# A change to a kernel

A Trainium2 kernel in Tile for eight cores. Each change is traced through the code before it is run; then its result is given, and at the end why.

## The inputs

From the reference program:

~~~python
kernel_name = 'mk_metaformer_d1_conv_nhwc512_r4_15d77f'
_drawn_inputs = setup_float32
def setup_float32(seed: int=0):
    np.random.seed(seed)
    _w = jnp.asarray
    def _rec_inputs():
        import jax
        import jax.numpy as jnp
        _gk = jax.random.key(0)
        x = -0.000125 + 0.9999 * jax.random.normal(jax.random.fold_in(_gk, 1), (16, 16, 16, 128), jnp.float32)
        return x
    x = _rec_inputs()
    def _L0_conv_setup():
        import jax, jax.numpy as jnp
        import numpy as np
        GROUPS = 8
        STRIDES = (1, 1)
        DILATION = (1, 1)
        key = jax.random.key(0)
        k1, k2, k3 = jax.random.split(key, 3)
        inputs = jax.random.normal(k1, (16, 16, 16, 128), dtype=jnp.float32)
        kernel = jax.random.normal(k2, (3, 3, 128 // GROUPS, 128), dtype=jnp.float32) * 0.05
        bias = jax.random.normal(k3, (128,), dtype=jnp.float32) * 0.05
        return {'inputs': inputs, 'kernel': kernel, 'bias': bias}
    _L0_conv_all = _L0_conv_setup()
    _L0_conv_in = {k: v for k, v in _L0_conv_all.items() if k in ('kernel', 'bias')}
    del _L0_conv_all
    def _L0_ffn_setup():
        import jax, jax.numpy as jnp
        import numpy as np
        B, S, D, H, E, K = (2, 512, 128, 256, 8, 2)
        def _moe(x, router_w, w_gate, w_up, w_down):
            bsz, seq, d = x.shape
            flat = x.reshape(-1, d)
            logits = flat @ router_w.T
            topk_vals, topk_idx = jax.lax.top_k(logits, K)
            topk_w = jax.nn.softmax(topk_vals, axis=-1)
            s = flat.shape[0]
            dense_w = jnp.zeros((s, E), dtype=flat.dtype).at[jnp.arange(s)[:, None], topk_idx].add(topk_w)
            g = jnp.einsum('sd,edh->esh', flat, w_gate)
            u = jnp.einsum('sd,edh->esh', flat, w_up)
            y = jnp.einsum('esh,ehd->esd', jax.nn.silu(g) * u, w_down)
            out = jnp.einsum('esd,se->sd', y, dense_w)
            return out.reshape(bsz, seq, d)
        key = jax.random.key(0)
        k1, k2, k3, k4, k5 = jax.random.split(key, 5)
        return {'x': jax.random.normal(k1, (B, S, D), dtype=jnp.float32), 'router_w': jax.random.normal(k2, (E, D), dtype=jnp.float32) * D ** (-0.5), 'w_gate': jax.random.normal(k3, (E, D, H), dtype=jnp.float32) * D ** (-0.5), 'w_up': jax.random.normal(k4, (E, D, H), dtype=jnp.float32) * D ** (-0.5), 'w_down': jax.random.normal(k5, (E, H, D), dtype=jnp.float32) * H ** (-0.5)}
    _L0_ffn_all = _L0_ffn_setup()
    _L0_ffn_in = {k: v for k, v in _L0_ffn_all.items() if k in ('router_w', 'w_gate', 'w_up', 'w_down')}
    del _L0_ffn_all
    return {'x': x, 'L0_conv_kernel': _L0_conv_in['kernel'], 'L0_conv_bias': _L0_conv_in['bias'], 'L0_ffn_router_w': _L0_ffn_in['router_w'], 'L0_ffn_w_gate': _L0_ffn_in['w_gate'], 'L0_ffn_w_up': _L0_ffn_in['w_up'], 'L0_ffn_w_down': _L0_ffn_in['w_down']}
def setup_float32(seed=0):
    import zlib
    import numpy as np
    out = dict(_drawn_inputs(seed))
    spreads = {}
    factors = {}
    for name, (base, spread) in spreads.items():
        noise = np.random.default_rng([zlib.crc32(name.encode()), seed]).standard_normal(out[name].shape)
        drawn = base * np.exp(spread * noise) if base else spread * noise
        out[name] = jnp.asarray(drawn.astype(out[name].dtype))
    for name, factor in factors.items():
        out[name] = (out[name] * factor).astype(out[name].dtype)
    return out
def setup_inputs():
    return {k: jnp.asarray(v).astype(jnp.bfloat16) for k, v in setup_float32(0).items()}
~~~

## The kernel

This version passes the check below.

~~~python
import concourse.bass as bass
from concourse import mybir
from concourse.libnrt import (
    PhysicalAddress,
    get_dma_mask_from_physical,
    logical_to_physical_core_id,
)
BF = mybir.dt.bfloat16
F32 = mybir.dt.float32
ACT = mybir.ActivationFunctionType
ALU = mybir.AluOpType
ENG = mybir.EngineType
NE = 8
NT = 4
NWARM = 10
PRE = (3,)
def input_shard_spec():
    return {"x": (("core_a", "core_b", "hbm"), None, None, None)}
def kernel(tc, ins, outs):
    nc = tc.nc
    x, ck, cb = ins["x"], ins["L0_conv_kernel"], ins["L0_conv_bias"]
    rw, wg, wu, wd = (
        ins["L0_ffn_router_w"],
        ins["L0_ffn_w_gate"],
        ins["L0_ffn_w_up"],
        ins["L0_ffn_w_down"],
    )
    out = outs[0]
    with (
        tc.sbuf_pool(name="const", bufs=1) as const,
        tc.sbuf_pool(name="ffn", bufs=5) as ffn,
        tc.psum_pool(name="pm", bufs=1) as pm,
        tc.psum_pool(name="pg", bufs=2) as pg,
        tc.psum_pool(name="pu", bufs=2) as pu,
        tc.psum_pool(name="po", bufs=2) as po,
        tc.psum_pool(name="pl", bufs=1) as pl,
        tc.manual_schedule(engines={ENG.PE, ENG.DVE, ENG.Activation, ENG.Pool}),
    ):
        recv = [nc.dram_tensor(f"recv{i}", [8, 128, 128], BF) for i in range(NT)]
        res = [const.tile([128, 128], BF, name=f"res{i}") for i in range(NT)]
        kst = const.tile([128, 9, 128], BF, name="kst")
        warm = const.tile([128, 256], BF, name="warm")
        xs = [const.tile([128, 2, 128], BF, name=f"xs{b}") for b in range(2)]
        xv = x.rearrange("b (t h) w c -> b (h w) t c", t=2)
        nc.vector.memset(kst[:, 0:5], 0.0)
        nc.gpsimd.memset(kst[:, 5:9], 0.0)
        nc.vector.memset(warm[:], 0.0)
        nc.sync.dma_start(out=xs[0][:, 0], in_=xv[0][:, 0])
        nc.sync.dma_start(out=xs[0][:, 1], in_=xv[0][:, 1])
        nc.scalar.dma_start(out=kst[0:16], in_=ck.rearrange("kh kw i o -> i (kh kw) o"))
        nc.sync.dma_start(out=xs[1][:], in_=xv[1])
        bias = const.tile([128, 128], BF, name="bias")
        nc.sync.dma_start(out=bias[:], in_=cb[:].partition_broadcast(128))
        rwT = const.tile([128, NE], BF, name="rwT")
        wgs = const.tile([128, NE, 256], BF, name="wgs")
        wus = const.tile([128, NE, 256], BF, name="wus")
        wds = const.tile([128, NE, 2, 128], BF, name="wds")
        wgv, wuv = wg.rearrange("e d h -> d e h"), wu.rearrange("e d h -> d e h")
        wdv = wd.rearrange("e (p c) d -> p e c d", c=2)
        nc.sync.dma_start(out=wgs[:, 0:2], in_=wgv[:, 0:2])
        with nc.allow_non_contiguous_dma("small transposed router load"):
            nc.sync.dma_start(out=rwT[:], in_=rw.rearrange("e d -> d e"))
        nc.sync.dma_start(out=wgs[:, 2:4], in_=wgv[:, 2:4])
        nc.sync.dma_start(out=wus[:, 0:4], in_=wuv[:, 0:4])
        nc.sync.dma_start(out=wds[:, 0:4], in_=wdv[:, 0:4])
        nc.sync.dma_start(out=wgs[:, 4:8], in_=wgv[:, 4:8])
        nc.sync.dma_start(out=wus[:, 4:8], in_=wuv[:, 4:8])
        nc.sync.dma_start(out=wds[:, 4:8], in_=wdv[:, 4:8])
        ident = const.tile([128, 128], BF, name="ident")
        avg = const.tile([128, 128], BF, name="avg")
        zsel = const.tile([128, 240], BF, name="zsel")
        shl = const.tile([128, 8, 16], BF, name="shl")
        shr = const.tile([128, 8, 16], BF, name="shr")
        xpad = [[const.tile([128, 288], BF, name=f"xpad{b}_{kw}") for kw in range(3)] for b in range(2)]
        eps1 = const.tile([128, 1], F32, name="eps1")
        eps2 = const.tile([128, 1], F32, name="eps2")
        scr = const.tile([128, 1], F32, name="scr")
        mhalf = const.tile([128, NT, 1], F32, name="mhalf")
        nc.vector.memset(eps1[:], 1e-6)
        nc.vector.memset(eps2[:], 1e-5)
        nc.vector.memset(mhalf[:], -0.5)
        nc.vector.memset(avg[:], 1.0 / 128)
        for b in range(2):
            for kw in range(3):
                nc.vector.memset(xpad[b][kw][:, 0:16], 0.0)
                nc.vector.memset(xpad[b][kw][:, 272:288], 0.0)
        nc.gpsimd.memset(zsel[:], 0.0)
        nc.gpsimd.affine_select(out=zsel[:], in_=zsel[:], compare_op=ALU.not_equal, fill=1.0,
                                base=112, pattern=[[-1, 240]], channel_multiplier=1)
        nc.gpsimd.memset(ident[:], 0.0)
        nc.gpsimd.affine_select(out=ident[:], in_=ident[:], compare_op=ALU.not_equal, fill=1.0,
                                base=0, pattern=[[-1, 128]], channel_multiplier=1)
        nc.gpsimd.memset(shl[:], 0.0)
        nc.gpsimd.memset(shr[:], 0.0)
        nc.gpsimd.affine_select(out=shl[:, :, 1:16], in_=shl[:, :, 1:16], compare_op=ALU.not_equal, fill=1.0,
                                base=0, pattern=[[-16, 8], [-1, 15]], channel_multiplier=1)
        nc.gpsimd.affine_select(out=shr[:, :, 0:15], in_=shr[:, :, 0:15], compare_op=ALU.not_equal, fill=1.0,
                                base=-1, pattern=[[-16, 8], [-1, 15]], channel_multiplier=1)
        perm = [shl[:].rearrange("p h w -> p (h w)"), ident[:], shr[:].rearrange("p h w -> p (h w)")]
        wps = pg.tile([128, 256], F32, name="wps", tag="pg")
        def warmup(n, cols=256):
            for _ in range(n):
                nc.tensor.matmul(wps[:, 0:cols], lhsT=warm[:, 0:128], rhs=warm[:, 0:cols], start=True, stop=True)
        kbd = const.tile([128, 9, 128], BF, name="kbd")
        def build_kernel():
            pools = [(po, "po"), (po, "po"), (pu, "pu")]
            for r, (pool, tag) in enumerate(pools):
                kps = pool.tile([128, 3, 128], F32, name=f"kps{r}", tag=tag)
                for g in range(8):
                    nc.tensor.matmul(kps[:, :, 16 * g : 16 * g + 16], lhsT=zsel[:, 112 - 16 * g : 240 - 16 * g],
                                     rhs=kst[:, 3 * r : 3 * r + 3, 16 * g : 16 * g + 16], start=True, stop=True)
                nc.scalar.copy(kbd[:, 3 * r : 3 * r + 3], kps[:])
        def small(name, n=1):
            return const.tile([128, n], F32, name=name)
        rs1 = [const.tile([128, 2, 1], F32, name=f"rs1_{b}") for b in range(2)]
        xh = [const.tile([128, 2, 128], BF, name=f"xh{b}") for b in range(2)]
        def ln1_stats(b):
            st = const.tile([128, 2, 6], F32, name=f"st1_{b}")
            mv = const.tile([128, 2, 2], F32, name=f"mv1_{b}")
            sd = const.tile([128, 2, 1], F32, name=f"sd1_{b}")
            for t in range(2):
                nc.vector.bn_stats(out=st[:, t], in_=xs[b][:, t])
            return mv, sd, st
        def ln1_aggr(b, mv, sd, st):
            for t in range(2):
                nc.vector.bn_aggr(out=mv[:, t], in_=st[:, t])
        def ln1_sqrt(mv, sd, st):
            nc.scalar.activation(sd[:], mv[:, :, 1:2], ACT.Sqrt, bias=eps1[:])
        def ln1_norm(b, mv, sd, st, eng):
            rs = rs1[b]
            for t in range(2):
                eng.tensor_scalar(out=xh[b][:, t], in0=xs[b][:, t], scalar1=mv[:, t, 0:1],
                                        scalar2=rs[:, t, 0:1], op0=ALU.subtract, op1=ALU.mult)
        def transposes(b):
            pts = {kw: pool.tile([128, 256], BF, name=f"pt{kw}", tag=tag)
                   for kw, pool, tag in ((1, pm, "pm"), (0, pg, "pg"), (2, pu, "pu"))}
            for kw in (1, 0, 2):
                for t in range(2):
                    nc.tensor.transpose(pts[kw][:, 128 * t : 128 * t + 128], xh[b][:, t], perm[kw])
            return pts
        def xpad_copy(b, pts, kw, copy):
            copy(xpad[b][kw][:, 16:272], pts[kw][:])
        tt = [const.tile([128, 128], F32, name=f"tt{i}") for i in range(NT)]
        th = [const.tile([128, 128], BF, name=f"th{i}") for i in range(NT)]
        thT = [const.tile([128, 128], BF, name=f"thT{i}") for i in range(NT)]
        ths = [const.tile([128, NE, 128], BF, name=f"ths{i}") for i in range(NT)]
        wdg = [const.tile([128, NE, 128], BF, name=f"wdg{i}") for i in range(NT)]
        def conv(i, pool, tag):
            b, t = divmod(i, 2)
            cps = pool.tile([128, 128], F32, name="cps", tag=tag)
            nc.tensor.matmul(cps[:], lhsT=avg[:], rhs=bias[:], start=True, stop=False)
            ks = [(kh, kw) for kw in (1, 0, 2) for kh in range(3)]
            for kh, kw in ks:
                r0 = 8 * t + kh
                nc.tensor.matmul(cps[:], lhsT=xpad[b][kw][:, 16 * r0 : 16 * r0 + 128],
                                 rhs=kbd[:, 3 * kh + kw], start=False, stop=((kh, kw) == ks[-1]))
            return cps
        def residual(i, cps):
            b, t = divmod(i, 2)
            nc.vector.scalar_tensor_tensor(out=tt[i][:], in0=cps[:], scalar=0.0, in1=xs[b][:, t],
                                           op0=ALU.max, op1=ALU.add)
        mv2 = const.tile([128, NT, 2], F32, name="mv2")
        rs2 = const.tile([128, NT, 1], F32, name="rs2")
        def ln2_stats(i):
            st = small(f"st2_{i}", 6)
            nc.vector.bn_stats(out=st[:], in_=tt[i][:])
            return st
        def ln2_aggr(i, st):
            nc.vector.bn_aggr(out=mv2[:, i], in_=st[:])
        def ln2_sqrt(i):
            nc.scalar.activation(rs2[:, i], mv2[:, i, 1:2], ACT.Sqrt, bias=eps2[:])
        def ln2_pow(lo, hi):
            nc.gpsimd.tensor_scalar(out=rs2[:, lo:hi], in0=mv2[:, lo:hi, 1:2], scalar1=1e-5, scalar2=None, op0=ALU.add)
            nc.gpsimd.tensor_tensor(out=rs2[:, lo:hi], in0=rs2[:, lo:hi], in1=mhalf[:, lo:hi], op=ALU.pow)
        def ln2_norm(i, eng):
            eng.tensor_scalar(out=th[i][:], in0=tt[i][:], scalar1=mv2[:, i, 0:1],
                              scalar2=rs2[:, i, 0:1], op0=ALU.subtract, op1=ALU.mult)
        def tok_t(i, copy):
            pt2 = pm.tile([128, 128], BF, name="pt2", tag="pm")
            nc.tensor.transpose(pt2[:], th[i][:], ident[:])
            copy(thT[i][:], pt2[:])
        def logits(i, pool=pl, tag="lg"):
            lg = pool.tile([128, NE], F32, name="lg", tag=tag)
            nc.tensor.matmul(lg[:], lhsT=thT[i][:], rhs=rwT[:], start=True, stop=True)
            return lg
        def route(i, lg):
            top, nsm, mk = small(f"top{i}", 8), small(f"nsm{i}"), small(f"mk{i}", NE)
            nc.vector.max(out=top[:], in_=lg[:])
            nc.vector.tensor_scalar(out=mk[:], in0=lg[:], scalar1=top[:, 1:2], scalar2=0.5,
                                    op0=ALU.is_ge, op1=ALU.mult)
            nc.vector.tensor_scalar(out=nsm[:], in0=top[:, 0:1], scalar1=top[:, 1:2], scalar2=-0.5,
                                    op0=ALU.add, op1=ALU.mult)
            return nsm, mk
        def tanh(i, lg, nsm):
            tz = small(f"tz{i}", NE)
            nc.scalar.activation(tz[:], lg[:], ACT.Tanh, bias=nsm[:])
            return tz
        def weights(i, tz, mk):
            w = const.tile([128, NE], BF, name=f"w{i}")
            nc.vector.scalar_tensor_tensor(out=w[:], in0=tz[:], scalar=1.0, in1=mk[:],
                                           op0=ALU.add, op1=ALU.mult)
            return w
        def diag(i, w, step):
            for e in range(0, NE, step):
                nc.gpsimd.affine_select(
                    out=wdg[i][:, e : e + step], in_=w[:, e : e + step].unsqueeze(2).broadcast_to([128, step, 128]),
                    compare_op=ALU.is_equal, fill=0.0, base=0, pattern=[[0, step], [-1, 128]], channel_multiplier=1)
        def scaled(i, e, n, copy):
            sp = pm.tile([128, 4, 128], F32, name="sp", tag="pm")
            for j in range(n):
                nc.tensor.matmul(sp[:, j], lhsT=th[i][:], rhs=wdg[i][:, e + j], start=True, stop=True)
            copy(ths[i][:, e : e + n], sp[:, 0:n])
        ysb = [const.tile([128, NE, 128], BF, name=f"ysb{i}") for i in range(2)]
        ops, gq, uq, hq, yq = {}, {}, {}, {}, {}
        def gate(s):
            i, p = divmod(s, 4)
            gps = pg.tile([128, 2, 2, 128], F32, name="gps", tag="pg")
            for j in range(2):
                for c in range(2):
                    nc.tensor.matmul(gps[:, j, c], lhsT=wgs[:, 2 * p + j, c::2], rhs=thT[i][:], start=True, stop=True)
            sg = ffn.tile([128, 2, 2, 128], BF, name="sg")
            nc.scalar.activation(sg[:], gps[:], ACT.Silu)
            gq[s] = sg
        def up(s):
            i, p = divmod(s, 4)
            ups = pu.tile([128, 2, 2, 128], F32, name="ups", tag="pu")
            for j in range(2):
                e = 2 * p + j
                rhs = ths[i][:, e] if i in PRE else thT[i][:]
                for c in range(2):
                    nc.tensor.matmul(ups[:, j, c], lhsT=wus[:, e, c::2], rhs=rhs, start=True, stop=True)
            uq[s] = ups
        def hid(s):
            h = ffn.tile([128, 2, 2, 128], BF, name="h")
            nc.vector.tensor_tensor(out=h[:], in0=gq.pop(s)[:], in1=uq.pop(s)[:], op=ALU.mult)
            hq[s] = h
        def down(s, copy=nc.scalar.copy):
            i, p = divmod(s, 4)
            h = hq.pop(s)
            if i not in PRE:
                if p % 2 == 0:
                    yq[p // 2] = po.tile([128, 4, 128], F32, name="yps", tag="po")
                for j in range(2):
                    for c in range(2):
                        nc.tensor.matmul(yq[p // 2][:, 2 * (p % 2) + j], lhsT=h[:, j, c], rhs=wds[:, 2 * p + j, c],
                                         start=(c == 0), stop=(c == 1))
                if p % 2 and copy:
                    copy(ysb[i % 2][:, 2 * p - 2 : 2 * p + 2], yq[p // 2][:])
                return
            if p == 0:
                ops[i] = po.tile([128, 128], F32, name="ops", tag="po")
            for j in range(2):
                for c in range(2):
                    nc.tensor.matmul(ops[i][:], lhsT=h[:, j, c], rhs=wds[:, 2 * p + j, c],
                                     start=(p == 0 and j == 0 and c == 0), stop=(p == 3 and j == 1 and c == 1))
        def combine(i, lo, hi):
            if lo == 0:
                ops[i] = po.tile([128, 128], F32, name="ops", tag="po")
            for e in range(lo, hi):
                nc.tensor.matmul(ops[i][:], lhsT=wdg[i][:, e], rhs=ysb[i % 2][:, e], start=(e == 0), stop=(e == NE - 1))
        def final(i):
            nc.vector.tensor_tensor(out=res[i][:], in0=tt[i][:], in1=ops[i][:], op=ALU.add)
        vcopy, acopy = nc.vector.tensor_copy, nc.scalar.copy
        ov = out.rearrange("(r b) (t h) w c -> (h w) r (b t) c", b=2, t=2)
        od = out.rearrange("(r b) (t h) w c -> r (b t) (h w c)", b=2, t=2)
        def exchange(cc, i):
            for arm in tc.SwitchCoreId([ENG.Pool, ENG.SP], n=128):
                rank = arm.logical % 8
                if rank == 0:
                    if i == 0:
                        cc.wait_entry_barrier(synchronizes=[r[:, :, :] for r in recv])
                    nc.sync.dma_start(out=ov[:, 0, i], in_=res[i][:])
                    inc = sum(
                        get_dma_mask_from_physical(
                            logical_to_physical_core_id(arm.logical + r), arm.pa.phys
                        ).bit_count()
                        for r in range(1, 8)
                    )
                    cc.wait_inc(cc.sems[i], inc, acquire=[recv[i][1:8]])
                    nc.sync.dma_start(out=od[1:8, i], in_=recv[i][1:8].rearrange("r p c -> r (p c)"))
                else:
                    dst = PhysicalAddress.from_phys(
                        logical_to_physical_core_id(arm.logical - rank), node_id=arm.node_id_4
                    )
                    cc.remote_dma(
                        recv[i][rank], res[i][:], remote_sem=cc.sems[i],
                        pid=dst.pnc, routing_id=dst.rid,
                        dma_engine_mask=get_dma_mask_from_physical(arm.pa.phys, dst.phys),
                    )
        with tc.collective(replica_groups=[list(range(8))], shared_outs=[r[:, :, :] for r in recv], sems=NT) as cc:
            warmup(NWARM)
            dve, pool = nc.vector, nc.gpsimd
            n0 = ln1_stats(0)
            ln1_aggr(0, *n0)
            ln1_sqrt(*n0)
            build_kernel()
            nc.vector.reciprocal(rs1[0][:], n0[1][:])
            ln1_norm(0, *n0, dve)
            pt = transposes(0)
            n1 = ln1_stats(1)
            warmup(2, 128)
            xpad_copy(0, pt, 1, vcopy)
            xpad_copy(0, pt, 0, acopy)
            xpad_copy(0, pt, 2, vcopy)
            ln1_aggr(1, *n1)
            ln1_sqrt(*n1)
            c0 = conv(0, po, "po")
            residual(0, c0)
            nc.vector.reciprocal(rs1[1][:], n1[1][:])
            st0 = ln2_stats(0)
            ln2_aggr(0, st0)
            ln2_sqrt(0)
            ln1_norm(1, *n1, dve)
            c1 = conv(1, pl, "lg")
            pt = transposes(1)
            nc.scalar.activation(scr[:], eps1[:], ACT.Silu)
            nc.vector.reciprocal(rs2[:, 0], rs2[:, 0])
            ln2_norm(0, dve)
            xpad_copy(1, pt, 1, vcopy)
            tok_t(0, vcopy)
            xpad_copy(1, pt, 0, acopy)
            xpad_copy(1, pt, 2, vcopy)
            residual(1, c1)
            st1 = ln2_stats(1)
            ln2_aggr(1, st1)
            ln2_pow(1, 2)
            gate(0)
            up(0)
            lgs, rts, tzs, ws = {}, {}, {}, {}
            lgs[0] = logits(0)
            gate(1)
            c2 = conv(2, po, "po")
            up(1)
            hid(0)
            ln2_norm(1, dve)
            residual(2, c2)
            gate(2)
            c3 = conv(3, po, "po")
            tok_t(1, acopy)
            hid(1)
            st2 = ln2_stats(2)
            residual(3, c3)
            ln2_aggr(2, st2)
            ln2_pow(2, 3)
            st3 = ln2_stats(3)
            for s in range(2, 15):
                gate(s + 1)
                if s in (3, 5, 7, 8):
                    i = {3: 0, 5: 1, 7: 2, 8: 3}[s]
                    rts[i] = route(i, lgs[i])
                if s == 4:
                    ln2_norm(2, dve)
                up(s)
                if s in (5, 6):
                    tok_t({5: 2, 6: 3}[s], acopy)
                hid(s)
                if s == 2:
                    ln2_aggr(3, st3)
                    ln2_pow(3, 4)
                    ln2_norm(3, pool)
                if s < 14:
                    down(s - 2)
                if s in (3, 5, 7, 8):
                    i = {3: 0, 5: 1, 7: 2, 8: 3}[s]
                    tzs[i] = tanh(i, lgs[i], rts[i][0])
                    diag(i, weights(i, tzs[i], rts[i][1]), 4)
                if s in (4, 6):
                    i = {4: 1, 6: 2}[s]
                    lgs[i] = logits(i)
                if s == 7:
                    lgs[3] = logits(3, pm, "pm")
                if s in (6, 10, 14):
                    combine({6: 0, 10: 1, 14: 2}[s], 0, 4)
                if s in (10, 11):
                    scaled(3, 4 * s - 40, 4, acopy)
                if s in (7, 11):
                    combine({7: 0, 11: 1}[s], 4, 8)
                if s in (7, 11):
                    final({7: 0, 11: 1}[s])
                if s == 9:
                    exchange(cc, 0)
                if s == 12:
                    exchange(cc, 1)
            up(15)
            combine(2, 4, 8)
            hid(15)
            final(2)
            exchange(cc, 2)
            for s in range(12, 16):
                down(s)
            final(3)
            exchange(cc, 3)
~~~

## The check

Each version is built for the chip and then run in the instruction-level simulator with its race detector on. The run must end, and the outputs must be finite and agree with the reference within bounds. A version can fail by a data race, a semaphore race, a deadlock, NaN or inf, wrong values, a read of memory that it has not written, or a refusal by the build. The simulator fills memory that was never written with NaN and refuses most reads of bytes that still belong to an earlier tile. Tile gives a tile its slot at its first write; tiles of one tag take their slots in the order in which the code first writes them, while other ready work may be reordered; a deadlock over slots is found when the kernel is built.

## Change 1, to the kernel above

~~~diff
--- before.py
+++ after.py
@@ -126,9 +126,9 @@
                 nc.vector.bn_aggr(out=mv[:, t], in_=st[:, t])
         def ln1_sqrt(mv, sd, st):
             nc.scalar.activation(sd[:], mv[:, :, 1:2], ACT.Sqrt, bias=eps1[:])
-        def ln1_norm(b, mv, sd, st, eng):
+        def ln1_norm(b, mv, sd, st, eng, ts=(0, 1)):
             rs = rs1[b]
-            for t in range(2):
+            for t in ts:
                 eng.tensor_scalar(out=xh[b][:, t], in0=xs[b][:, t], scalar1=mv[:, t, 0:1],
                                         scalar2=rs[:, t, 0:1], op0=ALU.subtract, op1=ALU.mult)
         def transposes(b):
@@ -300,91 +300,92 @@
             n1 = ln1_stats(1)
             warmup(2, 128)
             xpad_copy(0, pt, 1, vcopy)
+            ln1_aggr(1, *n1)
             xpad_copy(0, pt, 0, acopy)
+            ln1_sqrt(*n1)
             xpad_copy(0, pt, 2, vcopy)
-            ln1_aggr(1, *n1)
-            ln1_sqrt(*n1)
             c0 = conv(0, po, "po")
+            nc.vector.reciprocal(rs1[1][:], n1[1][:])
+            ln1_norm(1, *n1, dve, (0,))
             residual(0, c0)
-            nc.vector.reciprocal(rs1[1][:], n1[1][:])
+            ln1_norm(1, *n1, dve, (1,))
             st0 = ln2_stats(0)
             ln2_aggr(0, st0)
             ln2_sqrt(0)
-            ln1_norm(1, *n1, dve)
             c1 = conv(1, pl, "lg")
             pt = transposes(1)
+            xpad_copy(1, pt, 1, vcopy)
+            xpad_copy(1, pt, 0, acopy)
+            xpad_copy(1, pt, 2, acopy)
             nc.scalar.activation(scr[:], eps1[:], ACT.Silu)
             nc.vector.reciprocal(rs2[:, 0], rs2[:, 0])
             ln2_norm(0, dve)
-            xpad_copy(1, pt, 1, vcopy)
+            c2 = conv(2, po, "po")
+            residual(1, c1)
             tok_t(0, vcopy)
-            xpad_copy(1, pt, 0, acopy)
-            xpad_copy(1, pt, 2, vcopy)
-            residual(1, c1)
+            c3 = conv(3, po, "po")
             st1 = ln2_stats(1)
+            residual(2, c2)
             ln2_aggr(1, st1)
             ln2_pow(1, 2)
             gate(0)
             up(0)
+            residual(3, c3)
+            st2 = ln2_stats(2)
+            st3 = ln2_stats(3)
+            ln2_aggr(2, st2)
+            ln2_aggr(3, st3)
+            ln2_pow(2, 4)
             lgs, rts, tzs, ws = {}, {}, {}, {}
             lgs[0] = logits(0)
             gate(1)
-            c2 = conv(2, po, "po")
             up(1)
             hid(0)
             ln2_norm(1, dve)
-            residual(2, c2)
             gate(2)
-            c3 = conv(3, po, "po")
             tok_t(1, acopy)
             hid(1)
-            st2 = ln2_stats(2)
-            residual(3, c3)
-            ln2_aggr(2, st2)
-            ln2_pow(2, 3)
-            st3 = ln2_stats(3)
+            ln2_norm(2, pool)
+            ln2_norm(3, pool)
             for s in range(2, 15):
                 gate(s + 1)
-                if s in (3, 5, 7, 8):
-                    i = {3: 0, 5: 1, 7: 2, 8: 3}[s]
+                if s in (3, 5, 6, 8):
+                    i = {3: 0, 5: 1, 6: 2, 8: 3}[s]
                     rts[i] = route(i, lgs[i])
-                if s == 4:
-                    ln2_norm(2, dve)
                 up(s)
-                if s in (5, 6):
-                    tok_t({5: 2, 6: 3}[s], acopy)
+                if s in (4, 6):
+                    tok_t({4: 2, 6: 3}[s], acopy)
                 hid(s)
-                if s == 2:
-                    ln2_aggr(3, st3)
-                    ln2_pow(3, 4)
-                    ln2_norm(3, pool)
-                if s < 14:
+                if s < 12:
                     down(s - 2)
-                if s in (3, 5, 7, 8):
-                    i = {3: 0, 5: 1, 7: 2, 8: 3}[s]
+                if s == 12:
+                    down(10)
+                    combine(2, 0, 4)
+                    down(11)
+                if s in (3, 5, 6, 8):
+                    i = {3: 0, 5: 1, 6: 2, 8: 3}[s]
                     tzs[i] = tanh(i, lgs[i], rts[i][0])
                     diag(i, weights(i, tzs[i], rts[i][1]), 4)
-                if s in (4, 6):
-                    i = {4: 1, 6: 2}[s]
-                    lgs[i] = logits(i)
+                if s == 4:
+                    lgs[1] = logits(1)
+                if s == 5:
+                    lgs[2] = logits(2, pm, "pm")
                 if s == 7:
-                    lgs[3] = logits(3, pm, "pm")
-                if s in (6, 10, 14):
-                    combine({6: 0, 10: 1, 14: 2}[s], 0, 4)
-                if s in (10, 11):
-                    scaled(3, 4 * s - 40, 4, acopy)
-                if s in (7, 11):
-                    combine({7: 0, 11: 1}[s], 4, 8)
-                if s in (7, 11):
-                    final({7: 0, 11: 1}[s])
+                    lgs[3] = logits(3)
+                if s in (6, 10):
+                    combine({6: 0, 10: 1}[s], 0, 4)
+                if s in (9, 10):
+                    scaled(3, 4 * s - 36, 4, acopy)
+                if s in (7, 11, 13):
+                    combine({7: 0, 11: 1, 13: 2}[s], 4, 8)
+                if s in (7, 11, 13):
+                    final({7: 0, 11: 1, 13: 2}[s])
                 if s == 9:
                     exchange(cc, 0)
                 if s == 12:
                     exchange(cc, 1)
             up(15)
-            combine(2, 4, 8)
             hid(15)
-            final(2)
             exchange(cc, 2)
             for s in range(12, 16):
                 down(s)
~~~

### Trace

1. The diff, hunk by hunk:
 - `ln1_norm` gains `ts=(0, 1)`; the loop runs over `ts` and touches `xh[b]`.
 - `ln1_aggr(1)`/`ln1_sqrt` move in among the batch-0 `xpad_copy` calls: `mv1_1`, `sd1_1`, `xpad0_*`.
 - Reciprocal and `ln1_norm(1)` go around `residual(0, c0)`, split by `ts`.
 - `xpad_copy(1, ...)` moves before the Silu preload; kw=2 goes from DVE to ACT.
 - `conv(2)`/`conv(3)` (tag "po") and residuals 1, 2, 3 move earlier; LN2 of 2 and 3 becomes one `ln2_pow(2, 4)`, with both norms on Pool.
 - Loop: route/tanh/diag of 2 move from s=7 to s=6; `tok_t(2)` from 5 to 4; `logits(2)` goes to s=5 under tag "pm"; `logits(3)` goes back to "lg".
 - `down` keeps s-2 up to s=11, and s=12 does 10 and 11 with `combine(2, 0, 4)` between; `combine(2, 4, 8)` and `final(2)` go to s=13; `scaled` goes to s=9, 10.

2. LN1. Does every `ts` get written? `(0,)` and then `(1,)` together write `xh[1][:, 0]` and `xh[1][:, 1]` before `transposes(1)`. `rs1[1]` is written by the reciprocal just ahead, and that reads `n1[1]`, the `sd` tile written by `ln1_sqrt(*n1)`. `mv` comes from `ln1_aggr(1, *n1)`, now one line earlier than its reader. Producers are all first.

3. Convolution inputs. `conv(2)` and `conv(3)` have b=1 and read `xpad[1][kw]`, whose three copies stand right after `transposes(1)`. The moved copy `xpad_copy(1, pt, 2, acopy)` reads PSUM and writes SBUF on ScalarE, a legal pair. The padding columns 0:16 and 272:288 are memset at the start. `residual(1, c1)` reads the "lg" bank; the next "lg" tile is `logits(0)`, later.

4. LN2. `ln2_pow(2, 4)` reads `mv2[:, 2:4, 1:2]`, after both aggregates, and `mhalf[:, 2:4]` is memset over all NT. `ln2_norm(2, pool)` takes `tt[2]`, `mv2`, `rs2`, all in SBUF, so Pool touches no PSUM. `th[2]` is ready ahead of `tok_t(2)` at s=4.

5. Tag "po", two slots A and B. kps0=A, kps1=B, c0=A, c2=B, c3=A. c3 needs `residual(0, c0)`, which is earlier. In the loop: y0a=B (s=2, after `residual(2)`), y0b=A (s=4, after `residual(3)`), y1a=B (s=6, y0a copied at s=3), ops0=A (s=6, y0b copied at s=5), y1b=B (s=8, y1a copied at s=7), y2a=A (s=10, `final(0)` at s=7), ops1=B (s=10, y1b copied at s=9), y2b=A (s=12, y2a copied at s=11), ops2=B (s=12, `final(1)` at s=11), ops3=A (tail, y2b copied by `down(11)`). No cycle on this tag.

6. Downs and `ffn` slots. s=2..11 gives downs 0..9 and s=12 gives 10 and 11: all twelve, once each. h tiles live after `hid(15)` are h12..h15; h15 takes h10's slot of five, read by `down(10)` at s=12. `combine(2, 0, 4)` reads `ysb[0][:, 0:4]`, copied by `down(9)` at s=11; `combine(2, 4, 8)` at s=13 reads the rest after `down(11)`. `wdg[2]` is complete from s=6. `exchange(cc, 2)` still follows `final(2)`.

7. Scaled. `4 * s - 36` gives 0 at s=9 and 4 at s=10, so `ths[3]` covers all 8 experts before `up(12)`. `wdg[3]` is filled by `diag` at s=8. Covered.

8. Tag "pg": wps, pt0 of batch 0, pt0 of batch 1 (in wps's slot, last used by `warmup(2, 128)` earlier), then gps0 onward; each gps is read by its own Silu at once. Tag "pu": kps2, pt2(0), pt2(1), ups0, ups1. ups0 needs pt2(0)'s slot and ups1 needs pt2(1)'s; both copies precede. ups(s+2) needs `hid(s)`, earlier by two trips.

9. Tag "lg", one slot: c1, lg0, lg1 (s=4), lg3 (s=7). lg0 is read by route and tanh at s=3; lg1 by both at s=5; lg3 at s=8. Each successor comes after its predecessor's last reader.

10. Tag "pm", one slot. Order of first writes: pt1(0), pt1(1), pt2 of tok 0, of tok 1, of tok 2 (s=4), lg2 (s=5, `lgs[2] = logits(2, pm, "pm")`), pt2 of tok 3 (s=6), sp (s=9), sp (s=10). Question: is lg2 finished with before tok 3 needs the bank?

11. Trip s=6 by hand: `gate(7)`; `rts[2] = route(2, lgs[2])`, in which DVE reads lg2 twice; `up(6)`; `tok_t(3, acopy)`; `hid(6)`; `down(4)`; then `tzs[2] = tanh(2, lgs[2], ...)`. The last is `nc.scalar.activation(tz[:], lg[:], ACT.Tanh, bias=nsm[:])`, a second read of lg2 by ScalarE. It stands after `tok_t(3)`.

12. The waits. In `tok_t(3)`, `nc.tensor.transpose(pt2[:], th[i][:], ident[:])` is the first write of the new "pm" tile, so it waits for lg2's release, which depends on all accessors, the tanh included. `copy(thT[3][:], pt2[:])` is on ScalarE and waits for the transpose. The tanh is on ScalarE behind that copy. `tc.manual_schedule(engines={ENG.PE, ENG.DVE, ENG.Activation, ENG.Pool})` keeps ScalarE in the written order, and the Trainium skill's PSUM page describes the ScalarE queue as strict FIFO. Hence: transpose waits for tanh, tanh waits behind the copy, the copy waits for the transpose. The cycle is closed.

13. Can anything break it? `bufs=1` on `pm` offers no second bank. `weights(2)`, which follows, reads only SBUF `tz` and `mk`. Before the change, lg2 sat under "lg" and the "pm" logits was lg3: written at s=7, tanh at s=8, and the next "pm" tile was `scaled` at s=10, so no "pm" allocation fell between its write and its tanh. Now tok 3 falls exactly between.

14. Weighing. Data coverage, the "po", "lg", "pg" and "pu" slots and the exchange order all hold. The one fault is the slot cycle on "pm" at s=6. It does not depend on timing, and slot deadlocks are found when the kernel is built, so it comes before any numeric result. The forecast is a deadlock among the `tok_t(3)` transpose, its ScalarE copy and `tanh(2)`.

Verdict before the run: it deadlocks (chance of passing: 4 in 100).

### Result

The version deadlocked.

~~~text
concourse.bass_interp.DeadlockException: Deadlock detected!
Tile pt2_553 (needed by I-554, InstMatmult from kernel.py::180) is waiting for a slot of tag 'pm' of pool 'pm' (bufs=1); all of that tag's slots are held by lg_533.
If the tiles on a line above must be live at the same time, raise bufs= for their tag or give some of them another tag.
Core 0, ins I-555, InstTensorCopy from kernel.py::181 deadlocked waiting for instruction I-554, InstMatmult from kernel.py::180 to complete in instruction I-555
Core 0, ins I-559, InstMatmult from kernel.py::245 deadlocked waiting for instruction I-554, InstMatmult from kernel.py::180 to start in instruction I-559
Core 0, ins I-560, InstMatmult from kernel.py::245 deadlocked waiting for instruction I-559, InstMatmult from kernel.py::245 to start in instruction I-560
Core 0, ins I-561, InstMatmult from kernel.py::245 deadlocked waiting for instruction I-560, InstMatmult from kernel.py::245 to start in instruction I-561
Core 0, ins I-564, InstActivation from kernel.py::196 deadlocked waiting for instruction I-555, InstTensorCopy from kernel.py::181 to start in instruction I-564
Core 0, ins I-566, InstTensorScalarPtr from kernel.py::200 deadlocked waiting for instruction I-564, InstActivation from kernel.py::196 to complete in instruction I-566
Core 0, ins I-567, InstTensorScalarAffineSelect from kernel.py::205 deadlocked waiting for instruction I-566, InstTensorScalarPtr from kernel.py::200 to complete in instruction I-567
Core 0, ins I-568, InstTensorScalarAffineSelect from kernel.py::205 deadlocked waiting for instructio
~~~

## Trying a fix

Steps 10 to 12 found it: lg_533 is the "pm" tile of `logits(2)`, I-554 and I-555 are the transpose and copy of `tok_t(3)`, and I-564 is `tanh(2)`. A repair must take `logits(2)` off "pm"; "lg" is free once `tanh(1)` has run.

~~~diff
--- before.py
+++ after.py
@@ -370,5 +370,5 @@
                     lgs[1] = logits(1)
                 if s == 5:
-                    lgs[2] = logits(2, pm, "pm")
+                    lgs[2] = logits(2)
                 if s == 7:
                     lgs[3] = logits(3)
~~~

On "lg" the order becomes c1, lg0, lg1 at s=4, lg2 at s=5, lg3 at s=7. In trip 5 `tanh(1)` stands before `logits(2)`, and `tanh(2)` in trip 6 before `logits(3)`, so each release comes first. On "pm", `tok_t(3)` follows the finished `tok_t(2)`. The moved downs, combines and finals find their "po" slots free. The remaining risk is a race or a value error that the deadlock hid; a recount finds none. Chance of passing: 93 in 100.

The patched version passed the check.

The run confirms that with lg2 on "lg" the build finds no slot cycle and the simulated results agree; the patched version was not run on a chip. The patch cures the fault and keeps the earlier routing of tile 2. It gives up lg2's separate bank: `logits(2)` now waits for `tanh(1)`. "A repair must take `logits(2)` off "pm"" is false: moving `tok_t(3)` ahead of `logits(2)` also opens the cycle.

## Why change 1 failed

The deciding rule is that a one-slot tag's next tile waits for the old tile's last reader. If that reader stands behind a consumer of the new tile on the same in-order engine, the wait never ends. The rule comes from Tile's slot release together with the written order that `tc.manual_schedule` keeps. Before the change the router logits of tile 2 stood on "lg", outside the transposes' tag, and that protected these lines.

On a chip. The build stops while the instructions are being ordered, so no program exists and nothing reaches a chip.

The trace in hindsight. Steps 10 to 12 decided it, and the slot order and the three waits that they trace hold. Step 11 miscounts one read: after DVE's two reads of lg2 the tanh is the third, and it is the only one by ScalarE. The cycle does not rest on that count.

Step 2 has one false detail, which does not touch the verdict: `ln1_aggr(1, *n1)` is not one line ahead of its reader. Its first reader, `ln1_sqrt(*n1)`, stands two lines below it, with `xpad_copy(0, pt, 0, acopy)` between. The producer still comes first.

The first result bears out that ScalarE keeps the written order here, and it supports step 13: `bufs=1` left no second slot. The slot orders for `po`, `pg` and `pu` in steps 5 and 8 recount correctly, and the patched version, which leaves those tags alone, passed. It adds lg2 to the `lg` order of step 9, between lg1 and lg3, where each release still comes first. No second fault showed.

To carry over. When a tile moves to another tag, list that tag's first writes in order and find, for each tile, the later first write that takes its slot; with `bufs=1` that is the next one. A last reader written before that first write, as in the patch, is the simple case. A reader written after it is a fault only if it waits, for example through its data or its place on an in-order engine, for that first write. A reader that shares an in-order engine with the new tile's copy and stands behind it does so.
